# A change to a kernel

A Trainium2 kernel in raw Bass. Each change is traced through the code before it is run; then its result is given, and at the end why.

## The inputs

The reference program's inputs, by name, type and shape:

~~~text
x: float32 [4, 512, 128]
ctx_1024: float32 [4, 77, 128]
L0_ffn_gate_w: float32 [128, 8]
L0_ffn_bias: float32 [8]
L0_ffn_up_w: float32 [8, 128, 512]
L0_ffn_up_b: float32 [8, 512]
L0_ffn_down_w: float32 [8, 512, 128]
L0_ffn_down_b: float32 [8, 128]
L0_ffn_sw_up: float32 [128, 512]
L0_ffn_sb_up: float32 [512]
L0_ffn_sw_down: float32 [512, 128]
L0_ffn_sb_down: float32 [128]
~~~

## The kernel

This version passes the check below. Parts that the changes do not touch are left out, as marked.

~~~python
from contextlib import ExitStack
import concourse.bass as bass
from concourse import mybir
F32 = mybir.dt.float32
F16 = mybir.dt.float16
BF16 = mybir.dt.bfloat16
U32 = mybir.dt.uint32
ALU = mybir.AluOpType
ACT = mybir.ActivationFunctionType
AX_X = mybir.AxisListType.X
P = 128
B, S, H = 4, 512, 128
SMALL = 77
TILES = B * S // P
TPB = S // P
BLOCKS = 16
# ... lines 17 to 22 left out
PER = 3
QS = -(-(SMALL + 1) // PER)
ABOVE = PER * QS - SMALL
GROUP = 32
# ... lines 27 to 30 left out
PAD = BLOCKS - 1
PITCH = B * S
DRAM_ROWS = SMALL + 2 * PAD + (B - 1) * BLOCKS
CHOICE_PITCH = 2 * PITCH
# ... lines 35 to 37 left out
E, TOP = 8, 2
I = 4 * H
NCH = I // P
SLOTS = 2
Y_SLOTS = 4
HALVES = 2
# ... lines 44 to 49 stand in the diff
def build(nc, x, ctx_in, gate_w, gate_b, up_w, up_b, down_w, down_b, sw_up, sb_up, sw_down, sb_down, out):
    with ExitStack() as stack:
        def sb(name, shape, dt=F32):
            return stack.enter_context(nc.sbuf_tensor(name, shape, dt))
        def sem(name):
            return stack.enter_context(nc.semaphore(name))
        banks = [stack.enter_context(nc.psum_tensor(f"bank{i}", [P, 512], F32)) for i in range(8)]
# ... lines 57 to 76 left out
        ident = sb("ident", [P, P])
        ones = sb("ones", [P, SMALL])
        scale_up = sb("scale_up", [P, P])
        minus_one = sb("minus_one", [P, P], F16)
        eps = sb("eps", [P, 1])
        stats = sb("stats", [P, TILES, 6])
        mv = sb("mv", [P, TILES, 2])
        sd = sb("sd", [P, TILES])
        rstd = sb("rstd", [P, TILES])
        shift = sb("shift", [P, TILES])
        row_and_place = sb("row_and_place", [P, TILES, H + 2])
        y = row_and_place[:, :, 0:H]
# ... lines 89 to 91 left out
        ctxsq = sb("ctxsq", [SMALL, H])
        aa = sb("aa", [SMALL, B])
        dist = sb("dist", [SMALL, B, S])
# ... lines 95 to 100 stand in the diff
        def halves(arena, first, n=1):
            return arena[:, first * S // 2:(first + n) * S // 2].bitcast(F16)
        targets = [halves(arena_b, 2 * PER + k) for k in range(PER)]
# ... lines 104 to 125 left out
        gate_b_sb = sb("gate_b_sb", [P, E])
# ... lines 127 to 130 left out
        gatesT = sb("gatesT", [P, TILES * E])
        same_token = sb("same_token", [P, TILES, E])
        logits = sb("logits", [P, TILES, E])
        score = sb("score", [P, TILES, E])
        score2 = sb("score2", [P, TILES, E])
        top = sb("top", [P, TOP, TILES])
        is_top = sb("is_top", [P, TILES, E])
        met = sb("met", [P, TILES, E])
        pick = sb("pick", [P, TOP, TILES, E])
        picked = sb("picked", [P, TILES, E], F16)
        denom = sb("denom", [P, TILES])
        part = sb("part", [P, TOP, TILES, E])
# ... lines 143 to 159 stand in the diff
        tile_expert = sb("tile_expert", [1, EXPERT_TILES], U32)
        yT_hi = arena_a[:, 0:TILES * P // 2].bitcast(F16)
        yT_lo = arena_a[:, TILES * P // 2:TILES * P].bitcast(F16)
        by_token = arena_b[:, 0:TILES * H], arena_c[:, 0:TILES * H]
        accT = arena_d[:, 0:B * S]
        bias_of_tile = arena_a[:, 0:TILES * H]
        def within(arena, start, shape, dt=F32):
# ... lines 167 to 185 left out
        hid_lo, at = within(arena_g, 0, (SLOTS, HALVES, I * PARTS // HALVES), F16)
# ... lines 187 to 190 left out
            shared_lo.append(half)
        shared_lo.append(within(arena_d, S_LAST, (NCH, S), F16)[0])
# ... lines 193 to 199 stand in the diff
        peak_eps = sb("peak_eps", [P, B, TPB])
# ... lines 201 to 207 stand in the diff
        small_ld = sem("small_ld")
        stage_ld = [sem(f"stage_ld{e}") for e in range(E + 1)]
# ... lines 210 to 256 left out
        added_in_psum = sem("added_in_psum")
        x2_ready = sem("x2_ready")
# ... lines 259 to 267 left out
        weights_ready = sem("weights_ready")
        stats2_ready = sem("stats2_ready")
        var2_ready = sem("var2_ready")
        sd2_ready = sem("sd2_ready")
        rstd2_ready = sem("rstd2_ready")
        shift_ready = sem("shift_ready")
        y2_ready = sem("y2_ready")
        y2T_in_psum = sem("y2T_in_psum")
        y2T_hi_ready = sem("y2T_hi_ready")
        y2T_lo_ready = sem("y2T_lo_ready")
        logits_in_psum = sem("logits_in_psum")
        logits_ready = sem("logits_ready")
        score_ready = sem("score_ready")
        route = sem("route")
        aside_ready = sem("aside_ready")
        picked_ready = sem("picked_ready")
        ranks_in_psum = sem("ranks_in_psum")
        gates_ready = sem("gates_ready")
        gatesT_in_psum = sem("gatesT_in_psum")
        gatesT_ready = sem("gatesT_ready")
        bias_cleared = sem("bias_cleared")
        bias_in = sem("bias_in")
        slots_ready = sem("slots_ready")
        table_ready = sem("table_ready")
        zeroed = sem("zeroed")
        scattered = sem("scattered")
        second_rows = sem("second_rows")
        place_kept = sem("place_kept")
        x_row_in = [sem(f"x_row_in{k}") for k in range(SLOTS)]
# ... lines 297 to 318 left out
        out_done = sem("out_done")
        x_tiles = x.rearrange("b (n p) d -> b p n d", p=P)
# ... lines 321 to 328 stand in the diff
        TERM_BANKS = 7, 4
        BOUNDS_BANK = 7
        def batch_tiles(b):
            return slice(b * TPB, (b + 1) * TPB)
        def group_list(g):
            return list(range(g * TPB, (g + 1) * TPB))
# ... lines 335 to 340 left out
        def tiles_of_yT(v, g):
            return v.rearrange("p (t c) -> p t c", c=P)[:, batch_tiles(g), :]
# ... lines 343 to 362 left out
        def summed(n):
            return banks[n // TPB][:, n % TPB * H:(n % TPB + 1) * H]
# ... lines 365 to 383 left out
        def _(sp):
            for b in range(B):
                sp.dma_start(x_sb[:, batch_tiles(b), :], x_tiles[b]).then_inc(x_in[b], 16)
            sp.wait_ge(big_ready, 1)
# ... lines 388 to 390 left out
            for b in range(B):
                sp.wait_ge(dist_ready, b + 1)
                sp.dma_start(matrix_rows(dist_dram, 0, SMALL, b, b + 1), dist[:, b:b + 1, :]).then_inc(dist_out, 16)
            sp.wait_ge(pad_out, 16 * 2)
            sp.wait_ge(dist_out, 16 * B)
            for k, (s0, s1) in enumerate(zip(DIST_BOUNDS, DIST_BOUNDS[1:])):
                sp.dma_start(dsk[:, s0:s1, 1:W + 1], skewed(dist_dram, s0, s1)).then_inc(dsk_in[k], 16)
            sp.dma_start(bias_ld[0:E * NCH, :], up_b.rearrange("e (c p) -> (e c) p", p=P)).then_inc(small_ld, 16)
            sp.dma_start(bias_ld[E * NCH:(E + 1) * NCH, :], sb_up.rearrange("(c p) -> c p", p=P)
                         ).then_inc(small_ld, 16)
            sp.dma_start(gate_ld[:], gate_w).then_inc(small_ld, 16)
            sp.dma_start(gate_b_sb[:], gate_b.partition_broadcast(P)).then_inc(small_ld, 16)
            sp.dma_start(shared_b[:], sb_down.rearrange("(d a) -> d a", a=1)).then_inc(small_ld, 16)
            for e in range(E + 1):
                sp.dma_start(piece(2 * e), up_w[e] if e < E else sw_up).then_inc(stage_ld[e], 16)
                sp.dma_start(piece(2 * e + 1).rearrange("p (c d) -> p c d", d=H),
# ... lines 407 to 414 stand in the diff
                         ).then_inc(above_out, 16)
            sp.wait_ge(above_out, 16)
            def ship(k):
                s0, s1 = SHIP_BOUNDS[k], SHIP_BOUNDS[k + 1]
                sp.wait_ge(compared, s1)
                sp.dma_start(skewed_choice(s0, s1), choice[:, s0:s1].rearrange("l s a w -> l s (a w)")
# ... lines 421 to 423 left out
            sp.wait_ge(choice_out[0], 16)
            sp.wait_ge(choice_out[1], 16)
            read_rows(sp, 1, range(B))
            ship(2)
            ship(3)
            for k in (2, 3):
# ... lines 430 to 437 stand in the diff
            for j in range(SLOTS, EXPERT_TILES):
                sp.wait_ge(xT_in_psum, j - SLOTS + 1)
                sp.wait_ge(place_kept, j - SLOTS + 1)
                load(j, j % SLOTS)
                if j == SLOTS:
                    sp.wait_ge(bias_cleared, 1)
                if j < SLOTS + TILES:
                    t = j - SLOTS
                    sp.dma_start(bias_of_tile[t * E:(t + 1) * E, t * H:(t + 1) * H], down_b).then_inc(bias_in, 16)
            for k in range(Y_SLOTS):
                sp.wait_ge(y_row_out[k], 16 * PARTS * len(range(k, EXPERT_TILES, Y_SLOTS)))
            read_results(sp, 0)
            for b in range(B):
                sp.wait_ge(result_ready, b + 1)
                sp.dma_start(out_tiles[b], result[:, b, :, :]).then_inc(out_done, 16)
            sp.wait_ge(out_done, 16 * B)
        @block.gpsimd
        def _(pool):
            pool.memset(ident[:], 0.0).then_inc(pool_step, 1)
# ... lines 457 to 466 left out
            pool.affine_select(out=ends[:], in_=ends[:], compare_op=ALU.not_equal, fill=1.0, base=1 - BLOCKS,
                               pattern=[[-BLOCKS, B]], channel_multiplier=1).then_inc(pads_ready, 1)
# ... lines 469 to 475 left out
            pool.affine_select(out=own_q[:], in_=own_q[:], compare_op=ALU.not_equal, fill=1.0, base=0,
                               pattern=[[-GROUP, B], [-1, QS]], channel_multiplier=1)
            pool.affine_select(out=own_row[:], in_=own_row[:], compare_op=ALU.not_equal, fill=1.0, base=2,
                               pattern=[[-PER * GROUP, B], [-1, SMALL + 6]], channel_multiplier=PER)
            pool.affine_select(out=of_batch[:], in_=of_batch[:], compare_op=ALU.is_ge, fill=0.0, base=0,
                               pattern=[[-GROUP, B]], channel_multiplier=1).then_inc(pool_step, 1)
            pool.wait_ge(pool_step, 4)
            pool.affine_select(out=of_batch[:], in_=of_batch[:], compare_op=ALU.is_ge, fill=0.0, base=GROUP - 1,
                               pattern=[[GROUP, B]], channel_multiplier=-1)
            pool.tensor_tensor(own_q[:, 0:2], own_q[:, 0:2], own_q[:, 2:4], ALU.add)
            pool.tensor_tensor(own_row[:, 0:2], own_row[:, 0:2], own_row[:, 2:4], ALU.add).then_inc(pool_step, 1)
            pool.wait_ge(pool_step, 5)
# ... lines 488 to 509 stand in the diff
                               pattern=[[-1, P]], channel_multiplier=1)
            pool.affine_select(out=minus_one[:], in_=minus_one[:], compare_op=ALU.not_equal, fill=-1.0, base=0,
                               pattern=[[-1, P]], channel_multiplier=1).then_inc(split_const_ready, 1)
            pool.wait_ge(small_hi, 1)
            pool.tensor_tensor(gate_lo[:], gate_ld[:], gate_hi[:], ALU.subtract).then_inc(weights_ready, 1)
            pool.wait_ge(weights_ready, 1)
            pool.wait_ge(d2_in_psum, B)
            pool.memset(row_plane, 0.0).then_inc(rows_cleared, 1)
            def meet(q, column):
                group = slice(GROUP, 2 * GROUP)
                return pool.tensor_copy(met_at[group, q, :].unsqueeze(2), exits[group, :, column])
            pool.wait_ge(rows_cleared, 1)
            pool.wait_ge(whole_exits_ready, 1)
            walk(pool, 1, meet).then_inc(walked_by_pool, 1)
# ... lines 524 to 543 stand in the diff
                pool.tensor_copy(result_place[:, j * PARTS:(j + 1) * PARTS], x_row[:, j % SLOTS, :, H]
                                 ).then_inc(place_kept, 1)
# ... lines 546 to 548 left out
            for j in range(EXPERT_TILES):
                if j + ahead < EXPERT_TILES:
# ... lines 551 to 561 left out
        def _(act):
# ... lines 563 to 618 left out
            def meet(q, column):
                group = slice(0, GROUP)
                return act.activation(met_at[group, q, :].unsqueeze(2), exits[group, :, column], ACT.Copy)
            act.wait_ge(whole_exits_ready, 1)
            walk(act, 0, meet).then_inc(walked_by_act, 1)
# ... lines 624 to 649 stand in the diff
                    act.wait_ge(s_down_done, b + 1)
                    act.activation(accT[:, b * S:(b + 1) * S], banks[S_DOWN_BANKS[b % 2]][:], ACT.Identity,
                                   bias=shared_b[:]).then_inc(accT_ready, 1)
                for n in range(B * NCH):
                    act.wait_ge(s_up_done, n + 1)
                    if n >= 2:
                        act.wait_ge(s_hid_ready, n - 1)
                    act.activation(shared_g[:, n % 2, :], banks[S_UP_BANKS[n % 2]][:], ACT.Gelu,
# ... lines 658 to 664 stand in the diff
                    keep_down(b)
            def x_high(j, k):
                act.wait_ge(xT_in_psum, j + 1)
                act.activation(xT_hi[:, k, :], banks[XT_BANKS[k]][:, 0:ET], ACT.Copy).then_inc(xT_hi_ready, 1)
            def gelu(j, k):
                for m in range(HALVES):
                    act.wait_ge(up_done, j * HALVES + (m + 1))
                    for q in range(NCH // HALVES):
                        cols = slice(q * ET, (q + 1) * ET)
                        bias = tile_bias[:, j:j + 1, m * (NCH // HALVES) + q]
                        last = act.activation(hid[:, k, m, cols], banks[UP_BANK + HALVES * k + m][:, cols], ACT.Gelu,
                                              bias=bias, scale=1.0 / WSCALE)
                    last.then_inc(gelu_done, 1)
            def y_copy(j):
                act.wait_ge(y_done, j + 1)
                if j >= Y_SLOTS:
                    act.wait_ge(y_row_out[j % Y_SLOTS], j // Y_SLOTS * (16 * PARTS))
# ... lines 682 to 707 left out
        def _(pe):
# ... lines 709 to 742 left out
            for k in range(1, TERMS):
# ... lines 744 to 749 left out
                mm.then_inc(term_in_psum, 1)
# ... lines 751 to 762 left out
            for end in range(2):
                o = banks[BOUNDS_BANK][0:SMALL, end * B:(end + 1) * B]
                for k in range(PER):
                    first = 2 + end + ABOVE - k
# ... lines 767 to 802 stand in the diff
                return pe.matmul(o, a_lo, b_hi, start=False, stop=stop)
            def shared_up(b, c):
# ... lines 805 to 807 left out
                w = slice(E * I + c * P, E * I + (c + 1) * P)
                t = slice(b * S, (b + 1) * S)
                three_passes(banks[S_UP_BANKS[n % 2]][:], up_hi[:, w], up_lo[:, w], yT_hi[:, t], yT_lo[:, t],
                             True, True).then_inc(s_up_done, 1)
            def shared_down(b):
# ... lines 813 to 816 left out
                for c in range(NCH):
                    w = slice(E * I + c * P, E * I + (c + 1) * P)
                    mm = three_passes(o, down_hi[:, w], down_lo[:, w], shared_hi[b][:, c, :], shared_lo[b][:, c, :],
                                      c == 0, c == NCH - 1)
                mm.then_inc(s_down_done, 1)
            def shared():
                for b in range(B + 2):
                    if b < B:
                        for c in range(NCH):
# ... lines 826 to 832 stand in the diff
            expert_reg = [pe.alloc_register(f"expert{k}") for k in range(SLOTS)]
            def turn(j, k):
                pe.wait_ge(x_row_in[k], (j // SLOTS + 1) * 16)
                for n in range(PARTS):
                    mm = pe.transpose(banks[XT_BANKS[k]][:, n * P:(n + 1) * P], x_row[:, k, n, 0:H], ident[:])
                mm.then_inc(xT_in_psum, 1)
            def up(j, k):
# ... lines 840 to 842 left out
                for m in range(HALVES):
                    for q in range(NCH // HALVES):
# ... lines 845 to 847 left out
                        mm = three_passes(o, up_hi[:, w], up_lo[:, w], xT_hi[:, k, :], xT_lo[:, k, :], True, True)
                    mm.then_inc(up_done, 1)
            def down(j, k):
                e = pe.snap(expert_reg[k], min_val=0, max_val=E - 1)
                pe.wait_ge(hid_ready, j * HALVES + HALVES)
                for n in range(PARTS):
                    for c in range(NCH):
                        w = bass.ds(e * I + c * P, P)
                        m, q = c // (NCH // HALVES), c % (NCH // HALVES)
                        h = slice(q * ET + n * P, q * ET + (n + 1) * P)
                        mm = three_passes(banks[Y_BANKS[k]][:, n * H:(n + 1) * H], hid_hi[:, k, m, h], hid_lo[:, k, m, h],
# ... lines 859 to 865 stand in the diff
            for j in range(EXPERT_TILES + SLOTS):
                if j >= SLOTS:
                    down(j - SLOTS, j % SLOTS)
                if j < EXPERT_TILES:
                    up(j, j % SLOTS)
                if j + SLOTS < EXPERT_TILES:
                    turn(j + SLOTS, j % SLOTS)
            pe.wait_ge(gelu_done, EXPERT_TILES * HALVES)
            pe.wait_ge(gatesT_ready, 1)
# ... lines 875 to 879 left out
            for b in range(B):
                pe.wait_ge(by_token_in[b], 16 * TOP)
# ... lines 882 to 884 left out
                mm.then_inc(total_in_psum, 1)
        @block.vector
        def _(dve):
            def norm_stats(src, tiles, done, stats_sem, var_sem):
                for n in tiles:
                    ins = dve.bn_stats(stats[:, n, :], src(n))
                ins.then_inc(stats_sem, 1)
                dve.wait_ge(stats_sem, done + 1)
                for n in tiles:
                    ins = dve.bn_aggr(mv[:, n, :], stats[:, n, :])
                ins.then_inc(var_sem, 1)
# ... lines 896 to 998 left out
            last.then_inc(met_step, 1)
# ... lines 1000 to 1007 left out
            dve.tensor_tensor(met_own[back], banks[WALK_BANK][back, 0:QS * PER].rearrange("p (q k) -> p k q", k=PER),
                              own(back), ALU.mult).then_inc(met_step, 1)
            dve.wait_ge(met_step, 2)
            dve.tensor_reduce(met_sum[:], met_own[:], AX_X, ALU.add).then_inc(met_step, 1)
            dve.wait_ge(met_step, 3)
            dve.tensor_tensor(met_batch[:], met_sum[:].unsqueeze(2).to_broadcast([P, PER, B]),
                              of_batch[:].unsqueeze(1).to_broadcast([P, PER, B]), ALU.mult).then_inc(met_ready, 1)
            dve.wait_ge(bounds_in_psum, 1)
# ... lines 1016 to 1050 stand in the diff
                steps[0] += 1
                ins.then_inc(route, 1)
# ... lines 1053 to 1108 stand in the diff
                    dve.wait_ge(s_gelu_done, n + 1)
                    dve.tensor_copy(shared_hi[b][:, c, :], shared_g[:, n % 2, :]).then_inc(s_hi_ready, 1)
                    dve.wait_ge(s_hi_ready, n + 1)
                    dve.tensor_tensor(shared_lo[b][:, c, :], shared_g[:, n % 2, :], shared_hi[b][:, c, :], ALU.subtract
                                      ).then_inc(s_hid_ready, 1)
                routed(dve.tensor_tensor(started[:], every_tile(tiles_before[:]), tile_nos, ALU.is_le))
                routed(dve.tensor_tensor(started[:], started[:], past[:], ALU.subtract))
                dve.wait_ge(up_bias_ready, 1)
                for c in range(NCH):
                    routed(dve.tensor_tensor(past[:], started[:], every_tile(up_bias[:, 0:E, c]), ALU.mult))
                    ins = dve.tensor_reduce(tile_bias[:, :, c], past[:], AX_X, ALU.add)
                    ins.then_inc(tile_bias_ready, 1)
# ... lines 1121 to 1173 left out
~~~

## The check

Each version is built for the chip and then run in the instruction-level simulator with its race detector on. The run must end, and the outputs must be finite and agree with the reference within bounds. A version can fail by a data race, a semaphore race, a deadlock, NaN or inf, wrong values, a read of memory that it has not written, or a refusal by the build. The simulator fills memory that was never written with NaN and refuses most reads of bytes that still belong to an earlier tile. The race detector takes semaphore waits and drains, with what follows from them, as order. Queue order serves between TensorE's matmuls and transposes, except in the row-tile case below; on another engine it does not order a compute instruction's write after an earlier compute instruction's read, whatever the distance. It also counts as data races, when nothing orders them, two engines on one PSUM bank and 32-partition quadrant, reads included; two matmuls from different row tiles of one tiling mode into one bank and quadrant; and two Pool instructions in which different Q7 cores both read or both write the same 16 partitions, the cores being counted from each operand's start partition. A wait on an engine's compute instruction covers its earlier compute instructions. Most reads of SBUF or PSUM bytes last written under another tensor's name are refused, padding included.

## Change 1, to the kernel above

~~~diff
--- before.py
+++ after.py
@@ -44,6 +44,10 @@
 ET = 2 * P
 PARTS = ET // P
 TILES_EACH = B * S // ET
+CAPACITY = B * S
+PAD_ROW = E * CAPACITY
+FILL_ROWS = 13
+ROUTED = (0, TPB), (TPB, TILES)
 EXPERT_TILES = (TOP * B * S + E * (ET - 1)) // ET
 WSCALE = 256.0
 OUT_SCALE = 0.1
@@ -95,6 +99,7 @@
         on_path = dist[:, 0:2, :].rearrange("p b s -> p (b s)").bitcast(BF16).rearrange("p (b s) -> p b s", s=S)
         held = dist[:, 2:4, :].rearrange("p b s -> p (b s)").bitcast(F16).rearrange("p (b s) -> p b s", s=S)
         x2 = sb("x2", [P, TILES, H])
+        padding = x2[:].rearrange("p n d -> p (n d)")[:, 0:FILL_ROWS * (H + 2)]
         def piece(n):
             return arena_d[:, n * I:(n + 1) * I] if n < D_PIECES else arena_g[:, (n - D_PIECES) * I:(n - D_PIECES + 1) * I]
         exits = arena_b[:, 0:PER * S].bitcast(F16).rearrange("p (k s) -> p k s", k=PER)
@@ -143,17 +148,22 @@
         gates = sb("gates", [P, TILES, E])
         not_earlier = sb("not_earlier", [P, P], F16)
         ones16 = sb("ones16", [P, P], F16)
-        carry_on = sb("carry_on", [P, E, TILES])
-        thresholds = sb("thresholds", [P, TILES_EACH])
+        carry_on = [sb(f"carry_on{i}", [P, E, t1 - t0]) for i, (t0, t1) in enumerate(ROUTED)]
+        first_row = sb("first_row", [P, len(ROUTED) + 1, E])
+        thresholds = sb("thresholds", [P, E, TILES_EACH])
         tile_no = sb("tile_no", [P, EXPERT_TILES])
-        running = sb("running", [P, E, TILES])
-        offset = sb("offset", [P, E, TILES])
+        running = [sb(f"running{i}", [P, E, t1 - t0]) for i, (t0, t1) in enumerate(ROUTED)]
+        offset = [sb(f"offset{i}", [P, E, t1 - t0]) for i, (t0, t1) in enumerate(ROUTED)]
         exceeds = sb("exceeds", [P, E, TILES_EACH])
         tiles_of = sb("tiles_of", [P, E])
         tiles_upto = sb("tiles_upto", [P, E])
         tiles_before = sb("tiles_before", [P, E])
         place = sb("place", [P, TILES, E])
-        slot = sb("slot", [P, TOP * TILES], U32)
+        slot = sb("slot", [P, TOP, TILES], U32)
+        unused = sb("unused", [P, E])
+        skipped = sb("skipped", [1, EXPERT_TILES, E])
+        tile_row_f = sb("tile_row_f", [1, EXPERT_TILES])
+        tile_row = sb("tile_row", [1, EXPERT_TILES], U32)
         past = sb("past", [P, EXPERT_TILES, E])
         started = sb("started", [P, EXPERT_TILES, E])
         tile_expert_f = sb("tile_expert_f", [1, EXPERT_TILES])
@@ -193,7 +203,6 @@
         x_row, at = within(arena_g, at, (SLOTS, PARTS, H + 2))
         row_and_place2, at = within(arena_c, 0, (TILES, H + 2))
         weight = row_and_place[:, :, H + 1], row_and_place2[:, :, H + 1]
-        padding = sb("padding", [P, H + 2])
         result_weight = sb("result_weight", [P, EXPERT_TILES * PARTS])
         result_place = sb("result_place", [P, EXPERT_TILES * PARTS], U32)
         peak = sb("peak", [P, B, TPB])
@@ -201,7 +210,7 @@
         inv_peak = sb("inv_peak", [P, B, TPB])
         dist_dram = nc.dram_tensor("dist_dram", (DRAM_ROWS, PITCH), F32, kind="Internal")
         choice_dram = nc.dram_tensor("choice_dram", (DRAM_ROWS, CHOICE_PITCH), F16, kind="Internal")
-        sorted_dram = nc.dram_tensor("sorted_dram", (EXPERT_TILES * ET, H + 2), F32, kind="Internal")
+        sorted_dram = nc.dram_tensor("sorted_dram", (PAD_ROW + ET, H + 2), F32, kind="Internal")
         expert_dram = nc.dram_tensor("expert_dram", (TOP * B * S, H), F32, kind="Internal")
         x_in = [sem(f"x_in{b}") for b in range(B)]
         ctx_ld = sem("ctx_ld")
@@ -321,8 +330,10 @@
         out_tiles = out.rearrange("b (n p) d -> b p n d", p=P)
         UP_BANK = 0
         XT_BANKS = 4, 7
-        S_DOWN_BANKS = 7, 5
-        S_UP_BANKS = 6, 3
+        S_DOWN_BANKS = 2, 3
+        S_UP_BANKS = 0, 1
+        GATES_BANK = 4
+        RANK_BANKS = 4, 5
         Y_BANKS = 5, 6
         SPLIT_BANKS = 5, 6
         WALK_BANK = 4
@@ -407,8 +418,9 @@
                              (down_w[e] if e < E else sw_down).rearrange("(c p) d -> p c d", p=P)
                              ).then_inc(stage_ld[e], 16)
             sp.wait_ge(ffn_const_ready, 1)
-            pads = sorted_dram.ap().rearrange("(j p) d -> p j d", p=P)
-            sp.dma_start(pads, padding[:].unsqueeze(1).to_broadcast([P, EXPERT_TILES * PARTS, H + 2])
+            each = (PAD_ROW + ET) // P
+            pads = sorted_dram.ap().rearrange("(p j r) d -> p j (r d)", j=each // FILL_ROWS, r=FILL_ROWS)
+            sp.dma_start(pads, padding.unsqueeze(1).to_broadcast([P, each // FILL_ROWS, FILL_ROWS * (H + 2)])
                          ).then_inc(zeroed, 16)
             sp.wait_ge(rows_cleared, 1)
             sp.dma_start(above_first, row_plane[0:B, 0:ABOVE * 2 * S].rearrange("b (t c) -> b t c", t=ABOVE)
@@ -430,8 +442,10 @@
                 sp.wait_ge(choice_out[k], 16)
                 read_rows(sp, k, range(B // 2))
             def load(j, k):
-                rows = sorted_dram.ap()[j * ET:(j + 1) * ET, :].rearrange("(p n) d -> p n d", n=PARTS)
-                sp.dma_start(x_row[:, k], rows).then_inc(x_row_in[k], 16)
+                first = sp.value_load(tile_row[0:1, j:j + 1], min_val=0, max_val=PAD_ROW)
+                sp.dma_start(x_row[:, k], sorted_dram.ap()[bass.ds(first, ET), :].rearrange("(p n) d -> p n d", n=PARTS)
+                             ).then_inc(x_row_in[k], 16)
+            sp.wait_ge(table_ready, 2)
             sp.wait_ge(scattered, 16 * TOP * TILES)
             for k in range(SLOTS):
                 load(k, k)
@@ -488,22 +502,26 @@
             pool.tensor_tensor(own_q[:, 0], own_q[:, 0], own_q[:, 1], ALU.add)
             pool.tensor_tensor(own_row[:, 0], own_row[:, 0], own_row[:, 1], ALU.add).then_inc(walk_const_ready, 1)
             pool.memset(same_token[:], 1.0)
-            pool.memset(padding[:], 0.0)
+            pool.memset(padding, 0.0)
             pool.memset(not_earlier[:], 0.0)
             pool.memset(scale_up[:], 0.0)
             pool.memset(minus_one[:], 0.0)
             pool.memset(ones16[:], 1.0)
-            pool.memset(carry_on[:], 1.0)
-            pool.iota(thresholds[:], pattern=[[ET, TILES_EACH]], base=0, channel_multiplier=0,
+            for kept in carry_on:
+                pool.memset(kept[:], 1.0)
+            pool.iota(thresholds[:], pattern=[[CAPACITY, E], [ET, TILES_EACH]], base=0, channel_multiplier=0,
+                      allow_small_or_imprecise_dtypes=True)
+            pool.iota(first_row[:, 0], pattern=[[CAPACITY, E]], base=0, channel_multiplier=0,
                       allow_small_or_imprecise_dtypes=True)
             pool.iota(row_and_place[:, :, H], pattern=[[P, TILES]], base=0, channel_multiplier=1,
                       allow_small_or_imprecise_dtypes=True)
             pool.iota(tile_no[:], pattern=[[1, EXPERT_TILES]], base=0, channel_multiplier=0,
                       allow_small_or_imprecise_dtypes=True).then_inc(pool_step, 1)
             pool.wait_ge(pool_step, 6)
-            pool.memset(carry_on[:, :, 0], 0.0)
+            for kept in carry_on:
+                pool.memset(kept[:, :, 0], 0.0)
             pool.memset(same_token[:, :, 0], 0.0)
-            pool.memset(padding[:, H:H + 1], float(TOP * B * S))
+            pool.memset(padding.rearrange("p (r d) -> p r d", d=H + 2)[:, :, H], float(TOP * B * S))
             pool.affine_select(out=not_earlier[:], in_=not_earlier[:], compare_op=ALU.is_ge, fill=-1.0, base=-1,
                                pattern=[[1, P]], channel_multiplier=-1).then_inc(ffn_const_ready, 1)
             pool.affine_select(out=scale_up[:], in_=scale_up[:], compare_op=ALU.not_equal, fill=WSCALE, base=0,
@@ -524,20 +542,25 @@
             pool.wait_ge(met_ready, 1)
             pool.iota(row_and_place2[:, :, H], pattern=[[P, TILES]], base=B * S, channel_multiplier=1,
                       allow_small_or_imprecise_dtypes=True).then_inc(second_rows, 1)
-            for g in range(TPB):
-                pool.wait_ge(y2_ready, g + 1)
-                pool.tensor_copy(row_and_place2[:, batch_tiles(g), 0:H], y[:, batch_tiles(g), :]
+            def second_copy(b):
+                pool.wait_ge(y2_ready, b + 1)
+                pool.tensor_copy(row_and_place2[:, batch_tiles(b), 0:H], y[:, batch_tiles(b), :]
                                  ).then_inc(second_rows, 1)
+            for b in range(B - 1):
+                second_copy(b)
             pool.wait_ge(zeroed, 16)
-            for k, src in enumerate((row_and_place, row_and_place2)):
-                pool.wait_ge(slots_ready, k + 1)
-                if k:
-                    pool.wait_ge(second_rows, 1 + B)
-                for t in range(TILES):
-                    pool.indirect_dma_start(
-                        out=sorted_dram.ap(), in_=src[:, t, :], in_offset=None,
-                        out_offset=bass.IndirectOffsetOnAxis(ap=slot[:, k * TILES + t:k * TILES + t + 1], axis=0)
-                    ).then_inc(scattered, 16)
+            for i, (t0, t1) in enumerate(ROUTED):
+                if i:
+                    second_copy(B - 1)
+                for k, src in enumerate((row_and_place, row_and_place2)):
+                    pool.wait_ge(slots_ready, TOP * i + k + 1)
+                    if k:
+                        pool.wait_ge(second_rows, 1 + (t1 // TPB if i else B - 1))
+                    for t in range(t0, t1):
+                        pool.indirect_dma_start(
+                            out=sorted_dram.ap(), in_=src[:, t, :], in_offset=None,
+                            out_offset=bass.IndirectOffsetOnAxis(ap=slot[:, k, t:t + 1], axis=0)
+                        ).then_inc(scattered, 16)
             def keep_place(j):
                 pool.wait_ge(x_row_in[j % SLOTS], 16 * (j // SLOTS + 1))
                 pool.tensor_copy(result_weight[:, j * PARTS:(j + 1) * PARTS], x_row[:, j % SLOTS, :, H + 1])
@@ -624,26 +647,39 @@
             def keep_sum(b):
                 act.activation(x2[:, batch_tiles(b), :], banks[b][:].rearrange("p (n d) -> p n d", d=H), ACT.Copy
                                ).then_inc(x2_ready, 1)
-            for g in range(TPB + 2):
-                if g < TPB:
-                    t = batch_tiles(g)
-                    act.wait_ge(var2_ready, g + 1)
-                    act.activation(sd[:, t], mv[:, t, 1], ACT.Sqrt, bias=eps[:]).then_inc(sd2_ready, 1)
-                if 0 < g <= TPB:
-                    act.wait_ge(shift_ready, g)
-                    for t in group_list(g - 1):
-                        last = act.activation(y[:, t, :], summed(t), ACT.Identity, bias=shift[:, t:t + 1],
-                                              scale=rstd[:, t:t + 1])
-                    last.then_inc(y2_ready, 1)
-                if g == 1:
-                    keep_sum(0)
-                if g > 1:
-                    act.wait_ge(y2T_in_psum, g - 1)
-                    act.activation(tiles_of_yT(yT_hi, g - 2), banks[4 + g - 2][:].rearrange("p (b t) -> p b t", t=P),
-                                   ACT.Copy).then_inc(y2T_hi_ready, 1)
-            act.wait_ge(logits_ready, 1)
-            act.activation(score[:], logits[:], ACT.Sigmoid).then_inc(score_ready, 1)
-            for b in range(1, B):
+            def deviation(g):
+                t = batch_tiles(g)
+                act.wait_ge(var2_ready, g + 1)
+                act.activation(sd[:, t], mv[:, t, 1], ACT.Sqrt, bias=eps[:]).then_inc(sd2_ready, 1)
+            def normalise(g):
+                act.wait_ge(shift_ready, g + 1)
+                for t in group_list(g):
+                    last = act.activation(y[:, t, :], summed(t), ACT.Identity, bias=shift[:, t:t + 1],
+                                          scale=rstd[:, t:t + 1])
+                last.then_inc(y2_ready, 1)
+            def turned_high(g):
+                act.wait_ge(y2T_in_psum, g + 1)
+                act.activation(tiles_of_yT(yT_hi, g), banks[4 + g][:].rearrange("p (b t) -> p b t", t=P),
+                               ACT.Copy).then_inc(y2T_hi_ready, 1)
+            def squash(i):
+                t = slice(*ROUTED[i])
+                act.wait_ge(logits_ready, i + 1)
+                act.activation(score[:, t], logits[:, t], ACT.Sigmoid).then_inc(score_ready, 1)
+            deviation(0)
+            normalise(0)
+            deviation(1)
+            normalise(1)
+            turned_high(0)
+            deviation(2)
+            deviation(3)
+            squash(0)
+            normalise(2)
+            turned_high(1)
+            normalise(3)
+            turned_high(2)
+            turned_high(3)
+            squash(1)
+            for b in range(B):
                 keep_sum(b)
             def shared():
                 def keep_down(b):
@@ -658,7 +694,7 @@
                                    bias=up_bias[:, E, n % NCH:n % NCH + 1], scale=1.0 / WSCALE).then_inc(s_gelu_done, 1)
                     if n == NCH - 1:
                         act.wait_ge(gatesT_in_psum, 1)
-                        act.activation(gatesT[:], banks[0][:, 0:TILES * E], ACT.Copy).then_inc(gatesT_ready, 1)
+                        act.activation(gatesT[:], banks[GATES_BANK][:, 0:TILES * E], ACT.Copy).then_inc(gatesT_ready, 1)
                     if n % NCH == NCH - 1 and n >= 3 * NCH - 1:
                         keep_down(n // NCH - 2)
                 for b in range(B - 2, B):
@@ -767,36 +803,49 @@
                     mm = pe.matmul(o, own_row[:, 0, first:first + SMALL], met_batch[:, k, :], start=k == 0,
                                    stop=k == PER - 1)
             mm.then_inc(bounds_in_psum, 1)
-            for g in range(B):
+            def add_rows(g):
                 pe.wait_ge(on_path_ready, g + 1)
                 for n in range(TPB):
                     for k in reversed(range(TERMS)):
                         mm = pe.matmul(summed(g * TPB + n), on_path[:, g, n * P:(n + 1) * P], ctx_terms[:, k, g, :],
                                        start=False, stop=n == TPB - 1 and k == 0)
                 mm.then_inc(added_in_psum, 1)
-            for g in range(TPB):
+            def turn_batch(g):
                 pe.wait_ge(y2_ready, g + 1)
                 for b, t in enumerate(group_list(g)):
                     mm = pe.transpose(banks[4 + g][:, b * P:(b + 1) * P], y[:, t, :], ident[:])
                 mm.then_inc(y2T_in_psum, 1)
-            pe.wait_ge(weights_ready, 1)
-            pe.wait_ge(x2_ready, 1)
-            for g in range(TPB):
+            def ask_gate(g):
                 pe.wait_ge(y2T_lo_ready, g + 1)
-                for t in group_list(g):
+                for n, t in enumerate(group_list(g)):
                     cols = slice(t * P, (t + 1) * P)
-                    o = banks[0][:, t * E:(t + 1) * E]
+                    o = banks[4 + g][:, n * E:(n + 1) * E]
                     pe.matmul(o, yT_hi[:, cols], gate_hi[:], start=True, stop=False)
                     pe.matmul(o, yT_hi[:, cols], gate_lo[:], start=False, stop=False)
                     mm = pe.matmul(o, yT_lo[:, cols], gate_hi[:], start=False, stop=True)
-            mm.then_inc(logits_in_psum, 1)
-            pe.wait_ge(picked_ready, 1)
-            chosen = picked[:].rearrange("p n e -> p e n")
-            pe.matmul(banks[4][:, 0:P], not_earlier[:], chosen, start=True, stop=True)
-            pe.matmul(banks[5][:, 0:P], ones16[:], chosen, start=True, stop=True).then_inc(ranks_in_psum, 1)
+                mm.then_inc(logits_in_psum, 1)
+            def count_rows(i):
+                t0, t1 = ROUTED[i]
+                n = E * (t1 - t0)
+                pe.wait_ge(picked_ready, i + 1)
+                chosen = picked[:, t0:t1].rearrange("p n e -> p e n")
+                o = banks[RANK_BANKS[i]]
+                pe.matmul(o[:, 0:n], not_earlier[:], chosen, start=True, stop=True)
+                pe.matmul(o[:, n:2 * n], ones16[:], chosen, start=True, stop=True).then_inc(ranks_in_psum, 1)
+            for g in range(B):
+                add_rows(g)
+            pe.wait_ge(weights_ready, 1)
+            turn_batch(0)
+            turn_batch(1)
+            ask_gate(0)
+            turn_batch(2)
+            count_rows(0)
+            turn_batch(3)
+            for g in range(1, B):
+                ask_gate(g)
+            count_rows(1)
             pe.wait_ge(x2_ready, B)
             pe.wait_ge(halves_lo, 2 * (E + 1))
-            pe.wait_ge(slots_ready, 1)
             def three_passes(o, a_hi, a_lo, b_hi, b_lo, start, stop):
                 pe.matmul(o, a_hi, b_hi, start=start, stop=False)
                 pe.matmul(o, a_hi, b_lo, start=False, stop=False)
@@ -826,7 +875,7 @@
                             shared_up(b, c)
                     if b == 0:
                         pe.wait_ge(gates_ready, 1)
-                        pe.transpose(banks[0][:, 0:TILES * E], gates[:].rearrange("p n e -> p (n e)"), ident[:]
+                        pe.transpose(banks[GATES_BANK][:, 0:TILES * E], gates[:].rearrange("p n e -> p (n e)"), ident[:]
                                      ).then_inc(gatesT_in_psum, 1)
                     if b >= 2:
                         shared_down(b - 2)
@@ -859,7 +908,6 @@
                                           down_hi[:, w], down_lo[:, w], c == 0, c == NCH - 1)
                 mm.then_inc(y_done, 1)
             shared()
-            pe.wait_ge(table_ready, 1)
             pe.wait_ge(accT_ready, B)
             for j in range(SLOTS):
                 turn(j, j)
@@ -1016,35 +1064,29 @@
             dve.tensor_copy(bounds[:].rearrange("p k b -> p (k b)"), banks[BOUNDS_BANK][0:SMALL, 0:2 * B]
                             ).then_inc(bounds_ready, 1)
             dve.wait_ge(bounds_ready, 1)
-            def trace_path(b):
+            def hold(b):
                 dve.tensor_scalar(held[:, b], columns[0:SMALL], bounds[:, 0, b:b + 1], bounds[:, 1, b:b + 1],
                                   ALU.max, ALU.min).then_inc(held_ready, 1)
+            def trace(b):
                 dve.wait_ge(held_ready, b + 1)
                 dve.tensor_tensor(on_path[:, b], held[:, b], columns[0:SMALL], ALU.is_equal).then_inc(on_path_ready, 1)
-            trace_path(0)
-            for g in range(TPB + 1):
-                if g < TPB:
-                    if g + 1 < TPB:
-                        trace_path(g + 1)
-                    t = batch_tiles(g)
-                    dve.wait_ge(added_in_psum, g + 1)
-                    norm_stats(summed, group_list(g), g, stats2_ready, var2_ready)
-                if g:
-                    t = batch_tiles(g - 1)
-                    dve.wait_ge(sd2_ready, g)
-                    dve.reciprocal(rstd[:, t], sd[:, t]).then_inc(rstd2_ready, 1)
-                    dve.wait_ge(rstd2_ready, g)
-                    dve.scalar_tensor_tensor(shift[:, t], mv[:, t, 0], -1.0, rstd[:, t], ALU.mult, ALU.mult
-                                             ).then_inc(shift_ready, 1)
-            for g in range(TPB):
+            def sum_stats(g):
+                dve.wait_ge(added_in_psum, g + 1)
+                norm_stats(summed, group_list(g), g, stats2_ready, var2_ready)
+            def spread(g):
+                t = batch_tiles(g)
+                dve.wait_ge(sd2_ready, g + 1)
+                dve.reciprocal(rstd[:, t], sd[:, t]).then_inc(rstd2_ready, 1)
+                dve.wait_ge(rstd2_ready, g + 1)
+                dve.scalar_tensor_tensor(shift[:, t], mv[:, t, 0], -1.0, rstd[:, t], ALU.mult, ALU.mult
+                                         ).then_inc(shift_ready, 1)
+            def turned_low(g):
                 dve.wait_ge(y2T_hi_ready, g + 1)
                 dve.tensor_tensor(tiles_of_yT(yT_lo, g), banks[4 + g][:].rearrange("p (b t) -> p b t", t=P),
                                   tiles_of_yT(yT_hi, g), ALU.subtract).then_inc(y2T_lo_ready, 1)
             def per_tile(v):
-                return v.unsqueeze(2).to_broadcast([P, TILES, E])
-            def per_expert(v):
-                return v.unsqueeze(1).to_broadcast([P, TILES, E])
-            def each_tile(v, n=TILES):
+                return v.unsqueeze(2).to_broadcast([P, v.shape[1], E])
+            def each_tile(v, n):
                 return v.unsqueeze(2).to_broadcast([P, E, n])
             steps = [0]
             def routed(ins, meanwhile=None):
@@ -1053,56 +1095,103 @@
                 if meanwhile:
                     meanwhile()
                 dve.wait_ge(route, steps[0])
-            dve.wait_ge(logits_in_psum, 1)
-            dve.scalar_tensor_tensor(logits[:], banks[0][:, 0:TILES * E].rearrange("p (n e) -> p n e", e=E),
-                                     1.0 / WSCALE, per_expert(gate_b_sb[:]), ALU.mult, ALU.add).then_inc(logits_ready, 1)
-            dve.wait_ge(score_ready, 1)
-            for k, sc in enumerate((score, score2)):
-                routed(dve.tensor_reduce(top[:, k, :], sc[:], AX_X, ALU.max))
-                routed(dve.tensor_tensor(is_top[:], sc[:], per_tile(top[:, k, :]), ALU.is_equal))
-                routed(dve.tensor_tensor_scan(met[:].rearrange("p n e -> p (n e)"), same_token[:].rearrange(
-                    "p n e -> p (n e)"), is_top[:].rearrange("p n e -> p (n e)"), 0.0, ALU.mult, ALU.add))
-                routed(dve.scalar_tensor_tensor(pick[:, k], met[:], 1.0, is_top[:], ALU.is_equal, ALU.mult))
-                if k == 0:
-                    routed(dve.scalar_tensor_tensor(score2[:], pick[:, 0], -4.0, score[:], ALU.mult, ALU.add))
-            dve.tensor_tensor(picked[:], pick[:, 0], pick[:, 1], ALU.add).then_inc(picked_ready, 1)
-            routed(dve.scalar_tensor_tensor(denom[:], top[:, 0, :], 1e-6, top[:, 1, :], ALU.add, ALU.add))
-            routed(dve.reciprocal(denom[:], denom[:]))
-            dve.wait_ge(ranks_in_psum, 1)
-            routed(dve.tensor_tensor_scan(running[:].rearrange("p e n -> p (e n)"),
-                                          carry_on[:].rearrange("p e n -> p (e n)"),
-                                          banks[5][:, 0:P], 0.0, ALU.mult, ALU.add),
-                   lambda: dve.tensor_tensor(weight[0], top[:, 0, :], denom[:], ALU.mult))
-            routed(dve.tensor_tensor(exceeds[:], each_tile(running[:, :, TILES - 1], TILES_EACH),
-                                     thresholds[:].unsqueeze(1).to_broadcast([P, E, TILES_EACH]), ALU.is_gt),
-                   lambda: dve.tensor_tensor(weight[1], top[:, 1, :], denom[:], ALU.mult))
-            routed(dve.tensor_reduce(tiles_of[:], exceeds[:], AX_X, ALU.add),
-                   lambda: dve.tensor_tensor(offset[:], banks[4][:, 0:P].rearrange("p (e n) -> p e n", e=E), running[:],
-                                             ALU.add).then_inc(aside_ready, 1))
-            routed(dve.tensor_tensor_scan(tiles_upto[:], ones[:, 0:E], tiles_of[:], 0.0, ALU.mult, ALU.add))
-            routed(dve.tensor_tensor(tiles_before[:], tiles_upto[:], tiles_of[:], ALU.subtract))
-            dve.wait_ge(aside_ready, 1)
-            routed(dve.scalar_tensor_tensor(place[:].rearrange("p n e -> p e n"), each_tile(tiles_before[:]), float(ET),
-                                            offset[:], ALU.mult, ALU.add))
-            routed(dve.tensor_tensor(part[:, 0], pick[:, 0], place[:], ALU.mult),
-                   lambda: dve.tensor_tensor(part[:, 1], pick[:, 1], place[:], ALU.mult).then_inc(aside_ready, 1))
-            with nc.allow_low_precision(reason="one whole number and zeros"):
+            def flat(v):
+                return v.rearrange("p n e -> p (n e)")
+            def keep_logits(g):
+                t = batch_tiles(g)
+                dve.wait_ge(logits_in_psum, g + 1)
+                return dve.scalar_tensor_tensor(
+                    logits[:, t], banks[4 + g][:, 0:TPB * E].rearrange("p (n e) -> p n e", e=E), 1.0 / WSCALE,
+                    gate_b_sb[:].unsqueeze(1).to_broadcast([P, TPB, E]), ALU.mult, ALU.add)
+            def choose(i):
+                t = slice(*ROUTED[i])
+                dve.wait_ge(score_ready, i + 1)
+                for k, sc in enumerate((score, score2)):
+                    routed(dve.tensor_reduce(top[:, k, t], sc[:, t], AX_X, ALU.max))
+                    routed(dve.tensor_tensor(is_top[:, t], sc[:, t], per_tile(top[:, k, t]), ALU.is_equal))
+                    routed(dve.tensor_tensor_scan(flat(met[:, t]), flat(same_token[:, t]), flat(is_top[:, t]), 0.0,
+                                                  ALU.mult, ALU.add))
+                    routed(dve.scalar_tensor_tensor(pick[:, k, t], met[:, t], 1.0, is_top[:, t], ALU.is_equal, ALU.mult))
+                    if k == 0:
+                        routed(dve.scalar_tensor_tensor(score2[:, t], pick[:, 0, t], -4.0, score[:, t],
+                                                        ALU.mult, ALU.add))
+                dve.tensor_tensor(picked[:, t], pick[:, 0, t], pick[:, 1, t], ALU.add).then_inc(picked_ready, 1)
+                routed(dve.scalar_tensor_tensor(denom[:, t], top[:, 0, t], 1e-6, top[:, 1, t], ALU.add, ALU.add))
+                routed(dve.reciprocal(denom[:, t], denom[:, t]))
                 for k in range(TOP):
-                    if k:
-                        dve.wait_ge(aside_ready, 2)
-                    dve.tensor_reduce(slot[:, k * TILES:(k + 1) * TILES], part[:, k], AX_X, ALU.add
-                                      ).then_inc(slots_ready, 1)
-            dve.wait_ge(slots_ready, 2)
+                    dve.tensor_tensor(weight[k][:, t], top[:, k, t], denom[:, t], ALU.mult)
+            def place_rows(i):
+                t0, t1 = ROUTED[i]
+                t, n = slice(t0, t1), t1 - t0
+                o = banks[RANK_BANKS[i]]
+                dve.wait_ge(ranks_in_psum, i + 1)
+                routed(dve.tensor_tensor_scan(running[i][:].rearrange("p e n -> p (e n)"),
+                                              carry_on[i][:].rearrange("p e n -> p (e n)"),
+                                              o[:, E * n:2 * E * n], 0.0, ALU.mult, ALU.add))
+                routed(dve.tensor_tensor(offset[i][:], o[:, 0:E * n].rearrange("p (e n) -> p e n", e=E), running[i][:],
+                                         ALU.add),
+                       lambda: dve.tensor_tensor(first_row[:, i + 1], first_row[:, i], running[i][:, :, n - 1], ALU.add
+                                                 ).then_inc(aside_ready, 1))
+                routed(dve.tensor_tensor(place[:, t].rearrange("p n e -> p e n"), each_tile(first_row[:, i], n),
+                                         offset[i][:], ALU.add))
+                routed(dve.tensor_tensor(part[:, 0, t], pick[:, 0, t], place[:, t], ALU.mult),
+                       lambda: dve.tensor_tensor(part[:, 1, t], pick[:, 1, t], place[:, t], ALU.mult
+                                                 ).then_inc(aside_ready, 1))
+                with nc.allow_low_precision(reason="one whole number and zeros"):
+                    for k in range(TOP):
+                        if k:
+                            dve.wait_ge(aside_ready, 2 * (i + 1))
+                        dve.tensor_reduce(slot[:, k, t], part[:, k, t], AX_X, ALU.add).then_inc(slots_ready, 1)
+            hold(0)
+            trace(0)
+            hold(1)
+            trace(1)
+            hold(2)
+            trace(2)
+            sum_stats(0)
+            hold(3)
+            spread(0)
+            trace(3)
+            sum_stats(1)
+            spread(1)
+            sum_stats(2)
+            sum_stats(3)
+            turned_low(0)
+            spread(2)
+            spread(3)
+            keep_logits(0).then_inc(logits_ready, 1)
+            choose(0)
+            place_rows(0)
+            for g in range(1, B):
+                turned_low(g)
+            for g in range(1, B):
+                ins = keep_logits(g)
+            ins.then_inc(logits_ready, 1)
+            choose(1)
+            place_rows(1)
+            dve.wait_ge(slots_ready, TOP * len(ROUTED))
             for k in range(TOP):
                 routed(dve.scalar_tensor_tensor(part[:, k], pick[:, k], WSCALE, per_tile(weight[k]),
                                                 ALU.mult, ALU.mult))
             dve.tensor_tensor(gates[:], part[:, 0], part[:, 1], ALU.add).then_inc(gates_ready, 1)
             def every_tile(v):
                 return v.unsqueeze(1).to_broadcast([P, EXPERT_TILES, E])
+            routed(dve.tensor_tensor(exceeds[:], each_tile(first_row[:, len(ROUTED)], TILES_EACH), thresholds[:],
+                                     ALU.is_gt))
+            routed(dve.tensor_reduce(tiles_of[:], exceeds[:], AX_X, ALU.add))
+            routed(dve.tensor_tensor_scan(tiles_upto[:], ones[:, 0:E], tiles_of[:], 0.0, ALU.mult, ALU.add),
+                   lambda: dve.tensor_scalar(unused[:], tiles_of[:], -float(ET), float(CAPACITY), ALU.mult, ALU.add))
             tile_nos = tile_no[:].unsqueeze(2).to_broadcast([P, EXPERT_TILES, E])
-            routed(dve.tensor_tensor(past[:], every_tile(tiles_upto[:]), tile_nos, ALU.is_le))
+            routed(dve.tensor_tensor(past[:], every_tile(tiles_upto[:]), tile_nos, ALU.is_le),
+                   lambda: dve.tensor_tensor(tiles_before[:], tiles_upto[:], tiles_of[:], ALU.subtract))
+            routed(dve.tensor_tensor(skipped[:], past[0:1], unused[0:1].unsqueeze(1).to_broadcast([1, EXPERT_TILES, E]),
+                                     ALU.mult))
             routed(dve.tensor_reduce(tile_expert_f[:], past[0:1], AX_X, ALU.add))
-            dve.tensor_scalar(tile_expert[:], tile_expert_f[:], float(E - 1), None, ALU.min).then_inc(table_ready, 1)
+            routed(dve.tensor_reduce(tile_row_f[:], skipped[:], AX_X, ALU.add),
+                   lambda: dve.tensor_scalar(tile_expert[:], tile_expert_f[:], float(E - 1), None, ALU.min
+                                             ).then_inc(table_ready, 1))
+            routed(dve.scalar_tensor_tensor(tile_row_f[:], tile_no[0:1], float(ET), tile_row_f[:], ALU.mult, ALU.add))
+            dve.tensor_scalar(tile_row[:], tile_row_f[:], float(PAD_ROW), None, ALU.min).then_inc(table_ready, 1)
             def shared():
                 for n in range(B * NCH):
                     b, c = n // NCH, n % NCH
~~~

### Trace

1. The diff in order.
   - Constants: CAPACITY = 2048, PAD_ROW = 16384, FILL_ROWS = 13, ROUTED = (0,4),(4,16).
   - `padding` stops being its own tensor and becomes the first 1690 floats of `x2`.
   - `carry_on`, `running` and `offset` are split in two. `first_row`, `unused`, `skipped`, `tile_row_f` and `tile_row` are new. `thresholds` and `slot` change shape.
   - `sorted_dram` grows to 16640 rows.
   - Banks: shared up uses 0,1 and shared down 2,3; gates use 4; ranks use 4,5.
   - SP: the fill DMA is reshaped, and `load` takes its row from `tile_row` after `table_ready` 2.
   - Pool: constants change, `second_copy` is added, and scatters go in two rounds.
   - ACT: the order changes, and every `keep_sum` comes after `squash(1)`.
   - PE: turns, gates and ranks are interleaved. The waits on `x2_ready` 1, `slots_ready` 1 and `table_ready` 1 go.
   - DVE: choosing and placing happen in two rounds, with a new tile table.

2. Shapes of the fill. 16640 / 128 = 130 rows a partition, which is 10 × 13. A source row is 13 × 130 = 1690 floats, and `x2` holds 16 × 128 = 2048. Both sides are [128, 10, 1690], so the view fits and the whole DRAM tensor is filled.

3. Does any wait cycle arise? DVE reaches `spread(1)` needing `sd2_ready` 2; ACT gives it after `normalise(0)`, which needs only `spread(0)`. `turned_low(0)` needs `y2T_hi_ready` 1, after `normalise(1)` and `turn_batch(0)`, both free by then. `squash(0)` follows `deviation(3)`, whose `var2_ready` 4 comes from `sum_stats(3)`, ahead of `turned_low(0)`. PE's `turn_batch(2)` needs `y2_ready` 3: `normalise(2)`, after `spread(2)`. `turned_high(3)` needs `turn_batch(3)`, behind `count_rows(0)`, behind `picked_ready` 1, which `choose(0)` gives. The chain finishes.

4. Banks 4 to 7. `ask_gate(g)` overwrites bank 4+g after `y2T_lo_ready` g+1, and that DVE read followed ACT's through `y2T_hi_ready`. `count_rows(0)` writes bank 4 after `picked_ready` 1, which covers `keep_logits(0)`; `count_rows(1)` writes bank 5 after `picked_ready` 2. The two rank matmuls share a bank in disjoint columns (0:32 and 32:64, then 0:96 and 96:192). Each has start=True, and neither accumulates further, so clearing bits loses nothing.

5. Banks 0 to 3 and the removed `slots_ready` wait. `shared_up` now starts in bank 0 after `pe.wait_ge(x2_ready, B)`, which covers all four copies out of banks 0 to 3. The gates transpose into bank 4 waits for `gates_ready`, which is after `place_rows(0)` read it. The first `turn` into bank 4 waits for `accT_ready` B; ACT's copy of `gatesT` precedes that.

6. Does PE still see `tile_expert` ready? `turn` waits for `x_row_in`, whose DMA SP issues only after `sp.wait_ge(table_ready, 2)`. The expert load in `up` is left out, but `up(j)` follows `turn(j)`, so the removed wait is covered.

7. Placement values. Round 0 starts from `first_row[:, 0]` = 2048e, and round 1 from that plus round 0's totals. `first_row[:, 1]` is written beside `offset[0]` and is covered by `aside_ready` 2 before round 1. The last totals exceed 2048e + 256m exactly once per tile used. For tile j of expert e, 256j plus the sum of (2048 − 256·tiles) over finished experts gives 2048e + 256(j − before). Past the last tile the sum is at least 16384, and `ALU.min` holds it at PAD_ROW, so 256 rows remain. EXPERT_TILES is 6136 // 256 = 23, and values stay small enough for exact fp32.

8. DVE temporaries. `unused` and `tiles_before` ride as `meanwhile`; the next waited route instruction comes after them, before their readers. `past` is overwritten in `shared` only after routed waits. `part` is rewritten after `slots_ready` 4. The second-round slices are disjoint from what round 0's scatters read.

9. Constants from Pool: DVE reads `carry_on` and `first_row` after `ranks_in_psum`. PE passed `weights_ready`, which Pool gives later than the constants. Scatter counts: `second_rows` 4 (iota plus three copies) for round 0 and 5 for round 1, both reached.

10. SP's `load` calls `value_load` 23 times. What the builder does with those registers is not printed, so no verdict rests on it.

11. The shared bytes: who orders `keep_sum` after the fill DMA? SP issues `sp.dma_start(pads, padding...)` with `then_inc(zeroed, 16)`; it reads `x2` floats 0:1690, which is tiles 0 to 12 and part of 13. `keep_sum(0)` writes tiles 0 to 3, and the later ones write the rest. The only printed wait on that semaphore is Pool's `pool.wait_ge(zeroed, 16)`.

12. Does anything lead from that Pool wait to ACT? After it Pool gives `scattered`, `second_rows` and, later, `place_kept` and `y_row_out`. Before `keep_sum`, ACT's printed waits are `whole_exits_ready`, `var2_ready`, `shift_ready`, `y2T_in_psum`, `logits_ready`. The last chains to PE and DVE through `y2T_lo_ready`, `picked_ready` and `ranks_in_psum`. None of these needs Pool past `zeroed`. `scattered` is waited on by SP, whose loads follow.

13. Could later SP DMAs supply the order? SP waits on `above_out` and `choice_out`, issued behind the fill, and path data reaches ACT from there. The Trainium skill, on DMA ordering, gives a later descriptor only the finished reads of its own queue on its own engine, and says nothing orders DMAs across the 16 engines. The above copy has 4 rows outermost, so it does not span the fill's engines. The fill is 8.65 MB. The passing code waits on the semaphores that its transfers raise. The stated check counts semaphore waits, and `zeroed` is not among ACT's. ACT lines 563 to 618 are left out; before the change ACT had no reason to wait on `zeroed`.

14. Weighing. Placement, banks and waits hold up, and the register use is only unknown. What remains is a DMA read of `x2` against ACT's write of the same bytes, with no semaphore path on any schedule. In time the fill would normally be over, so values should be right; a race report is forecast. What could save it is a detector that credits a later DMA on the same queue.

Verdict before the run: it fails with a data race (chance of passing: 32 in 100).

### Result

The version passed the check.

## Why change 1 passed

A near version failed with a data race:

~~~text
RaceCondition: Single-core race (core 0)
READ(tile_expert_f) without proper synchronization with prior op WRITE(tile_expert_f) which is DVE instruction #676, but this READ is only synchronized with DVE instructions through #675.
Prior Instruction I-7035 : DVE TensorReduce out=[dt.float32@tile_expert_f_set:[[23, 1], [1, 23]]] in=[dt.float32@past_set:[[184, 1], [8, 23], [1, 8]]] op=AluOpType.add axis=AxisListType.X 
[cut]
~~~

From that version to this one:

~~~diff
--- before.py
+++ after.py
@@ -1186,6 +1186,6 @@
                    lambda: dve.tensor_tensor(tiles_before[:], tiles_upto[:], tiles_of[:], ALU.subtract))
             routed(dve.tensor_tensor(skipped[:], past[0:1], unused[0:1].unsqueeze(1).to_broadcast([1, EXPERT_TILES, E]),
-                                     ALU.mult),
-                   lambda: dve.tensor_reduce(tile_expert_f[:], past[0:1], AX_X, ALU.add))
+                                     ALU.mult))
+            routed(dve.tensor_reduce(tile_expert_f[:], past[0:1], AX_X, ALU.add))
             routed(dve.tensor_reduce(tile_row_f[:], skipped[:], AX_X, ALU.add),
                    lambda: dve.tensor_scalar(tile_expert[:], tile_expert_f[:], float(E - 1), None, ALU.min
~~~

The place that could most easily break is the pair around `tile_expert_f`. `routed` increments `route` on its first instruction, runs `meanwhile`, then waits. A `meanwhile` instruction is therefore outside the wait just after it and is covered by the next `routed` wait, unless it has an increment of its own that is waited on, as with `aside_ready`.

In the near version the reduce into `tile_expert_f` was the `meanwhile` of `skipped`. The next `routed` issued the `tile_row_f` reduce, and its own `meanwhile` read `tile_expert_f` before any further wait. The message says this: the write is DVE instruction #676, and the read is synchronized only through #675, likely the `skipped` product.

In this version `routed(dve.tensor_reduce(tile_expert_f[:], past[0:1], AX_X, ALU.add))` carries its own increment and wait, so the `tile_expert` read follows a covered write. `unused` and `tiles_before` may stay as `meanwhile`: a complete `routed` step stands between each and its reader.

The deciding rule comes from the stated check (a wait on a compute instruction covers it and the engine's earlier compute instructions) with the code of `routed`; the message confirms it. The Vector engine page says that AWS's compiler, too, treats a same-engine read after write as needing a semaphore. The stale reads it measured went away with one intervening vector instruction, and in the near version the `tile_row_f` reduce stands between, so the fault shown here is one by the check's rule. The near version was not run on a chip.

The trace in hindsight. Step 13 went wrong. It took `sp.dma_start(pads, padding...)` against `keep_sum` as unordered because ACT has no printed wait on `zeroed`. It then tested only the four-row `above_out` copy. It did not follow the later SP transfers through `choice_out` to `on_path_ready` and ACT, although it named that route itself. The DMA page lets a later completion vouch for earlier reads on the same engine and queue. Likely the detector credits that; no message says which order it used. The printed lines do not prove the order on all 16 engines for the chip, so step 13 supported a doubt, not a forecast of a race. Step 14 then went further than the page allows: "no semaphore path on any schedule" cannot be said while ACT lines 563 to 618 and other waits are left out, and the race it forecast was not reported. The passing version has this pair, and the run reported nothing.

Step 8 checked `unused` and `tiles_before` but not `tile_expert_f`, whose read is itself a `meanwhile`. Reading `routed` line by line against that call shows that the preceding `routed` reduce must be waited on. The other counts hold: 16640 × 130 × 4 = 8,652,800 bytes, and 23 tiles.

To carry over. When vector instructions are slipped between an increment and its wait, check for each one that an increment of its own, or of a later compute instruction on that engine, is waited on before its first reader, or that a drain stands between them, including readers that are themselves slipped in.
